# Layer-normalised block with cumulative softmax pooling and gated feed-forward network

A Trainium2 kernel in raw Bass, and a series of changes to it. Each change is traced through the code, then its result is given.

The kernel handles 8192 tokens in 16 blocks of 512. Each compute engine walks the same stage list `ORDER` and carries out its own part of every stage: normalise and transpose (`La`, `Lb`), tanh scores (`S`), gated feed-forward (`G`, `D`), softmax (`M0` to `M3`), running weighted sums (`N0`, `N`, `Nl`) and the combining layer (`C`). PSUM groups take the eight banks in turn, and the tensor engine waits for the semaphore that frees a bank before it opens it again. Before the stages a guard measures the weights and writes `flag`, from which all compute engines choose either a narrow program of split fp16 operands or a wide fp32 one. Counting semaphores order every step between engines.

## The inputs

The reference program's inputs, by name, type and shape:

~~~text
L0_attn_x: float32 [2, 4096, 256]
L0_attn_W1: float32 [256, 256]
L0_attn_b1: float32 [256]
L0_attn_w2: float32 [1, 256]
L0_attn_b2: float32 [1]
L0_attn_Wc: float32 [256, 512]
L0_attn_bc: float32 [256]
L0_ffn_w_gate: int32 [768, 256]
L0_ffn_w_up: int32 [768, 256]
L0_ffn_w_down: int32 [256, 768]
~~~

## The kernel

This version passes the check below.

~~~python
from contextlib import ExitStack
import numpy as np
import concourse.bass as bass
from concourse import mybir
F32 = mybir.dt.float32
F16 = mybir.dt.float16
BF16 = mybir.dt.bfloat16
I32 = mybir.dt.int32
ALU = mybir.AluOpType
ACT = mybir.ActivationFunctionType
AX = mybir.AxisListType
P = 128
SEQS, SEQ_LEN, D, HID = 2, 4096, 256, 768
TOKENS = SEQS * SEQ_LEN
BLK = 512
PAIR = 2 * P
NBLK = TOKENS // BLK
BLK_SEQ = SEQ_LEN // BLK
TILES = TOKENS // P
TILES_SEQ = SEQ_LEN // P
KD = D // P
KH = HID // P
EPS = 1e-5
INV127 = float(np.float32(1.0 / 127.0))
INT_LIMIT = 127.0
FLOAT_LIMIT = 8.0
X_UP = 1024.0
W_UP = 4096.0
H_UP = 0.5
BANKS = 8
STAT_GROUPS = [[0], [1, 2, 3], [4, 5, 6, 7], list(range(8, NBLK))]
def plan_order():
    def ln(i):
        return [("La", i, 0), ("La", i, 1), ("Lb", i, 0), ("Lb", i, 1), ("S", i, 0), ("S", i, 1)]
    def pool(i, first):
        start = [("N0", i), ("N", i, 0), ("N", i, 1)]
        before = [] if first else [("C", i - 1, 0), ("C", i - 1, 1)]
        return start + before + [("Nl", i, 0), ("Nl", i, 1)]
    fill = {k: [] for k in range(NBLK)}
    fill[0] = [("T", 1)] + ln(1) + ln(2)
    for k in range(1, 7):
        fill[k] = ([("T", k + 1)] if k + 1 < len(STAT_GROUPS) else []) + ln(2 * k + 1) + ln(2 * k + 2)
    fill[7] = ln(NBLK - 1)
    fill[4] = [("M0", 0)] + fill[4][:3] + [("M1", 0)] + fill[4][3:6] + [("M2", 0)] + fill[4][6:9] \
        + [("M3", 0)] + fill[4][9:]
    pools = [0] * NBLK
    for k in range(5, NBLK):
        pools[k] = 1 if k < 10 else 2
    done = 0
    for k in range(5, NBLK):
        for _ in range(pools[k]):
            if done < NBLK - 1:
                fill[k] += pool(done, done == 0)
                done += 1
    fill[8] = [("M0", 1)] + fill[8][:2] + [("M1", 1)] + fill[8][2:4] + [("M2", 1)] + fill[8][4:] + [("M3", 1)]
    order = []
    for k in range(NBLK):
        slot = []
        for j in range(KH):
            slot.append([("G", k, j)])
            if j == 0 and k:
                slot[-1] += [("Gf", k - 1)]
            if j == 1 and k:
                slot[-1] += [("D", k - 1, 0), ("D", k - 1, 1)]
        rest = fill[k]
        for j in range(KH):
            order += slot[j]
            a, b = len(rest) * j // KH, len(rest) * (j + 1) // KH
            order += rest[a:b]
    last = NBLK - 1
    order += [("Gf", last)] + pool(done, False)[:3] + [("D", last, 0), ("D", last, 1)] \
        + pool(done, False)[3:]
    assert done == last
    order += [("C", last, 0), ("C", last, 1)]
    return order
COMMON = [("T", 0), ("La", 0, 0), ("La", 0, 1)]
ORDER = [("Wa", 0), ("Lb", 0, 0), ("Lb", 0, 1), ("Wb", 0), ("S", 0, 0), ("S", 0, 1)] + plan_order()
def plan_banks():
    groups = []
    for st in ORDER:
        kind, i = st[0], st[1]
        if kind in ("Lb", "S", "D", "C", "M1", "M2", "M3"):
            groups.append(st)
        elif kind == "G":
            groups += [("Gg",) + st[1:], ("Gu",) + st[1:]]
        elif kind == "N0":
            groups += [("Ne", i), ("Nr", i)]
    return groups
GROUPS = plan_banks()
GROUP_NO = {g: n for n, g in enumerate(GROUPS)}
TANHS = [st for st in ORDER if st[0] in ("S", "C")]
TANH_NO = {g: n for n, g in enumerate(TANHS)}
def block_kernel(nc, x, w1, wc, wg, wu, wd, b1, bc, w2, b2, ident_in, tri_in, fold_in, out):
    with ExitStack() as ctx:
        def sb(name, shape, dt):
            return ctx.enter_context(nc.sbuf_tensor(name, shape, dt))
        def sem(name):
            return ctx.enter_context(nc.semaphore(name))
        bank = [ctx.enter_context(nc.psum_tensor(f"bank{n}", [P, BLK], F32)) for n in range(BANKS)]
        xres = sb("xres", [P, TILES, D], F32)
        xt = sb("xt", [P, KD * TOKENS], F32)
        xt32 = xt[:, :].rearrange("p (k t) -> p k t", k=KD)
        xt16 = xt[:, :].bitcast(F16).rearrange("p (s k t) -> p s k t", s=2, k=KD)
        n_int, n_w1, n_wc = KH * D, KD * D, 2 * KD * D
        wide = sb("wide", [P, 3 * n_int + n_w1 + n_wc], F32)
        wg32, wu32, wd32 = (wide[:, n * n_int:(n + 1) * n_int] for n in range(3))
        w1_32 = wide[:, 3 * n_int:3 * n_int + n_w1].rearrange("p (k n) -> p k n", k=KD)
        wc_32 = wide[:, 3 * n_int + n_w1:].rearrange("p (k n) -> p k n", k=2 * KD)
        narrow = sb("narrow", [P, 3 * n_int + 2 * (n_w1 + n_wc)], F16)
        wg16, wu16, wd16 = (narrow[:, n * n_int:(n + 1) * n_int] for n in range(3))
        w1_16 = narrow[:, 3 * n_int:3 * n_int + 2 * n_w1].rearrange("p (s k n) -> p s k n", s=2, k=KD)
        wc_16 = narrow[:, 3 * n_int + 2 * n_w1:].rearrange("p (s k n) -> p s k n", s=2, k=2 * KD)
        H_RING = 8
        h16 = wide[:, 0:H_RING * BLK].bitcast(F16).rearrange("p (s r t) -> p s r t", s=2, r=H_RING)
        h32 = wide[:, H_RING * BLK:(H_RING + 2) * BLK].rearrange("p (r t) -> p r t", r=2)
        H_RING_WIDE = 7
        hw = narrow[:, 0:H_RING_WIDE * 2 * BLK].bitcast(F32).rearrange("p (r t) -> p r t", r=H_RING_WIDE)
        xnat = sb("xnat", [P, 2, 2, D], F32)
        sg = sb("sg", [P, 2, BLK], F32)
        th = sb("th", [P, 2, BLK], F32)
        erow = sb("erow", [P, BLK], F32)
        rrow = sb("rrow", [P, BLK], F32)
        ex = sb("ex", [P, KD, BLK], F32)
        num = sb("num", [P, KD, BLK], F32)
        cparts = sb("cparts", [P, KD * BLK], F32)
        c32 = cparts[:, :].rearrange("p (k t) -> p k t", k=KD)
        c16 = cparts[:, :].bitcast(F16).rearrange("p (s k t) -> p s k t", s=2, k=KD)
        ident = sb("ident", [P, P], F32)
        ident_b = sb("ident_b", [P, P], BF16)
        tri = sb("tri", [P, P], F32)
        ones = sb("ones", [P, P], F32)
        fold = sb("fold", [3 * TILES_SEQ, TILES_SEQ], BF16)
        w2b = sb("w2b", [P, D], F32)
        b2b = sb("b2b", [P, 1], F32)
        bias = sb("bias", [3 * 32, 2 * D], F32)
        bias_b = sb("bias_b", [3 * 32, 2 * D], BF16)
        ones_b = sb("ones_b", [3 * 32, P], BF16)
        junk = sb("junk", [P, D], F32)
        stats = sb("stats", [P, 32, 6], F32)
        mv = sb("mv", [P, TILES, 2], F32)
        rstd = sb("rstd", [P, TILES], F32)
        newton = sb("newton", [P, TILES], F32)
        eps = sb("eps", [P, 1], F32)
        score = sb("score", [P, TILES], F32)
        ee = sb("ee", [P, TILES], F32)
        sm = sb("sm", [P, 8, TILES_SEQ + 1], F32)
        mxb = sb("mxb", [P, P], F32)
        parts = sb("parts", [P, 2, 3, TILES_SEQ], BF16)
        erT = sb("erT", [3 * TILES_SEQ, SEQS, 2, P], BF16)
        guard = sb("guard", [P, 8], F32)
        flag = sb("flag", [1, 1], I32)
        s_x = [sem(f"s_x{i}") for i in range(NBLK)]
        s_w1, s_wc, s_wg, s_wu, s_wd, s_cst = map(sem, ("s_w1", "s_wc", "s_wg", "s_wu", "s_wd", "s_cst"))
        s_out = sem("s_out")
        v_set, v_ok, v_flag, v_bn, v_mv, v_rs, v_xn, v_xlo, v_s, v_h, v_hlo, v_d, v_num, v_ctx, v_clo, \
            v_y, v_m, v_w = map(sem, ("v_set", "v_ok", "v_flag", "v_bn", "v_mv", "v_rs", "v_xn", "v_xlo",
                                      "v_s", "v_h", "v_hlo", "v_d", "v_num", "v_ctx", "v_clo", "v_y",
                                      "v_m", "v_w"))
        a_sq, a_x, a_s, a_sg, a_h, a_er, a_c, a_y, a_e, a_w = map(
            sem, ("a_sq", "a_x", "a_s", "a_sg", "a_h", "a_er", "a_c", "a_y", "a_e", "a_w"))
        p_ok, p_x, p_s, p_g, p_u, p_d, p_y, p_er, p_m = map(
            sem, ("p_ok", "p_x", "p_s", "p_g", "p_u", "p_d", "p_y", "p_er", "p_m"))
        g_set, g_x, g_ex, g_w = map(sem, ("g_set", "g_x", "g_ex", "g_w"))
        N_CONST = 11
        M_STEPS = 14
        M_MAX, M_NEG, M_DEN, M_PARTS, M_T = 3, 4, 7, 13, 14
        RS_STEPS = 5
        G_SET = 9
        def half(t):
            return t.rearrange("p (a n) -> p a n", a=2)
        def tokens(i, pr):
            return slice(i * BLK + pr * PAIR, i * BLK + (pr + 1) * PAIR)
        block = ctx.enter_context(nc.Block())
        class Program:
            def __init__(self, wide_operands):
                self.wide = wide_operands
                if wide_operands:
                    self.passes = self.passes_int = [(0, 0)]
                    self.x_up = self.w_up = 1.0
                    self.silu_scale = self.up_scale = self.down_scale = 1.0
                    self.h_ring = H_RING_WIDE
                    self.weights_ready = {"Lb": [(g_set, G_SET)], "G": [(a_w, 1), (v_w, 1)], "D": [(g_w, 1)]}
                else:
                    self.passes, self.passes_int = [(0, 0), (1, 0), (0, 1)], [(0, 0), (1, 0)]
                    self.x_up, self.w_up = X_UP, W_UP
                    self.silu_scale = INV127 / X_UP
                    self.up_scale = H_UP * INV127 / X_UP
                    self.down_scale = INV127 / H_UP
                    self.h_ring = H_RING
                    self.weights_ready = {"Lb": [(g_set, G_SET)], "S": [(v_w, 1)], "G": [(a_w, 2), (v_w, 2)],
                                          "D": [(g_w, 1)], "C": [(v_w, 3)]}
                self.tanh_scale = 1.0 / (self.x_up * self.w_up)
            def xn(self, s, k, t):
                return xt32[:, k, t] if self.wide else xt16[:, s, k, t]
            def ctx(self, s, k, t):
                return c32[:, k, t] if self.wide else c16[:, s, k, t]
            def w1(self, s, k):
                return w1_32[:, k, :] if self.wide else w1_16[:, s, k, :]
            def wc(self, s, k):
                return wc_32[:, k, :] if self.wide else wc_16[:, s, k, :]
            def up(self, which, k, j):
                w = (wg32, wu32) if self.wide else (wg16, wu16)
                return w[which][:, k * HID + j * P:k * HID + (j + 1) * P]
            def down(self, k):
                return (wd32 if self.wide else wd16)[:, k * D:(k + 1) * D]
            def h(self, s, n, t):
                return hw[:, n % self.h_ring, t] if self.wide else h16[:, s, n % self.h_ring, t]
            def x_ready(self, i, pr):
                return (a_x if self.wide else v_xlo), 2 * i + pr + 1
            def h_ready(self, n):
                return (v_h if self.wide else v_hlo), n + 1
            def ctx_ready(self, i, k):
                return (a_c if self.wide else v_clo), KD * i + k + 1
            def freed(self, g):
                kind, i = g[0], g[1]
                if kind == "Lb":
                    return self.x_ready(i, g[2])
                if kind == "S":
                    return a_s, 2 * i + g[2] + 1
                if kind == "Gg":
                    return a_sg, KH * i + g[2] + 1
                if kind == "Gu":
                    return v_h, KH * i + g[2] + 1
                if kind == "D":
                    return v_d, 2 * i + g[2] + 1
                if kind == "C":
                    return a_y, 2 * i + g[2] + 1
                if kind == "Ne":
                    return a_er, 2 * i + 1
                if kind == "Nr":
                    return a_er, 2 * i + 2
                if kind == "M1":
                    return v_m, M_STEPS * i + M_NEG
                if kind == "M2":
                    return v_m, M_STEPS * i + M_DEN
                assert kind == "M3"
                return v_m, M_STEPS * i + M_T
        def tanh_freed(st):
            return (v_s if st[0] == "S" else v_y), 2 * st[1] + st[2] + 1
        def bank_of(g):
            return bank[GROUP_NO[g] % BANKS]
        def token_rows(a, i, pr=None):
            lo, n = (i * BLK, BLK) if pr is None else (tokens(i, pr).start, PAIR)
            return a[lo:lo + n, :].rearrange("(t p) d -> p t d", p=P)
        @block.sync
        def _(sp):
            for i in range(NBLK):
                sp.dma_start(xres[:, 4 * i:4 * i + 4, :], token_rows(x, i)).then_inc(s_x[i], 16)
            for i in range(NBLK):
                for pr in range(2):
                    sp.wait_ge(v_y, 2 * i + pr + 1)
                    sp.dma_start(token_rows(out, i, pr),
                                 xres[:, 4 * i + 2 * pr:4 * i + 2 * pr + 2, :]).then_inc(s_out, 16)
            sp.wait_ge(s_out, 16 * 2 * NBLK)
        def tensor_program(pe, pg):
            def open_bank(g):
                n = GROUP_NO[g]
                if n >= BANKS:
                    pe.wait_ge(*pg.freed(GROUPS[n - BANKS]))
                return bank[n % BANKS]
            def add_bias(dst, which):
                cols = slice(which * D, (which + 1) * D)
                if pg.wide:
                    pe.matmul(dst, ones[0:1, :], bias[0:1, cols], start=True, stop=False)
                else:
                    pe.matmul(dst, ones_b[:, :], bias_b[:, cols], start=True, stop=False)
            def stage(st):
                kind, i = st[0], st[1]
                if kind == "Lb":
                    pr = st[2]
                    b = open_bank(st)
                    pe.wait_ge(v_xn, 2 * i + pr + 1)
                    for k in range(KD):
                        for t in range(2):
                            mm = pe.transpose(b[:, (2 * k + t) * P:(2 * k + t + 1) * P],
                                              xnat[:, pr, t, k * P:(k + 1) * P], ident[:, :])
                    mm.then_inc(p_x, 1)
                elif kind == "S":
                    pr = st[2]
                    b = open_bank(st)
                    pe.wait_ge(*pg.x_ready(i, pr))
                    for t in range(2):
                        tok = slice(i * BLK + pr * PAIR + t * P, i * BLK + pr * PAIR + (t + 1) * P)
                        dst = b[:, t * D:(t + 1) * D]
                        add_bias(dst, 0)
                        todo = [(k, s) for k in range(KD) for s in pg.passes]
                        for n, (k, (sx, sw)) in enumerate(todo):
                            mm = pe.matmul(dst, pg.xn(sx, k, tok), pg.w1(sw, k),
                                           start=False, stop=n == len(todo) - 1)
                    mm.then_inc(p_s, 1)
                elif kind == "G":
                    j = st[2]
                    tok = slice(i * BLK, (i + 1) * BLK)
                    for which, done in ((0, p_g), (1, p_u)):
                        b = open_bank((("Gg", "Gu")[which], i, j))
                        if j == 0 and which == 0:
                            pe.wait_ge(*pg.x_ready(i, 1))
                        todo = [(k, s) for k in range(KD) for s in pg.passes_int]
                        for n, (k, (sx, sw)) in enumerate(todo):
                            mm = pe.matmul(b[:, :], pg.up(which, k, j), pg.xn(sx, k, tok),
                                           start=n == 0, stop=n == len(todo) - 1)
                        mm.then_inc(done, 1)
                elif kind == "D":
                    pr = st[2]
                    b = open_bank(st)
                    pe.wait_ge(*pg.h_ready(KH * i + KH - 1))
                    for t in range(2):
                        tok = slice(pr * PAIR + t * P, pr * PAIR + (t + 1) * P)
                        todo = [(k, s) for k in range(KH) for s in pg.passes_int]
                        for n, (k, (sh, sw)) in enumerate(todo):
                            mm = pe.matmul(b[:, t * D:(t + 1) * D], pg.h(sh, KH * i + k, tok), pg.down(k),
                                           start=n == 0, stop=n == len(todo) - 1)
                    mm.then_inc(p_d, 1)
                elif kind == "N0":
                    seq, t0 = i // BLK_SEQ, (i % BLK_SEQ) * (BLK // P)
                    if i % BLK_SEQ == 0:
                        pe.wait_ge(v_m, M_STEPS * seq + M_T)
                    for q, name in enumerate(("Ne", "Nr")):
                        b = open_bank((name, i))
                        for t in range(BLK // P):
                            mm = pe.matmul(b[:, t * P:(t + 1) * P],
                                           fold[:, t0 + t:t0 + t + 1].to_broadcast([3 * TILES_SEQ, P]),
                                           erT[:, seq, q, :], start=True, stop=True)
                        mm.then_inc(p_er, 1)
                elif kind == "C":
                    pr = st[2]
                    b = open_bank(st)
                    pe.wait_ge(*pg.ctx_ready(i, KD - 1))
                    for t in range(2):
                        blk = slice(pr * PAIR + t * P, pr * PAIR + (t + 1) * P)
                        tok = slice(i * BLK + blk.start, i * BLK + blk.stop)
                        dst = b[:, t * D:(t + 1) * D]
                        add_bias(dst, 1)
                        todo = [(k, s) for k in range(2 * KD) for s in pg.passes]
                        for n, (k, (sx, sw)) in enumerate(todo):
                            lhs = pg.ctx(sx, k, blk) if k < KD else pg.xn(sx, k - KD, tok)
                            mm = pe.matmul(dst, lhs, pg.wc(sw, k), start=False, stop=n == len(todo) - 1)
                    mm.then_inc(p_y, 1)
                elif kind == "M1":
                    b = open_bank(st)
                    pe.wait_ge(v_m, M_STEPS * i + M_MAX)
                    pe.transpose(b[:, 0:P], mxb[:, :], ident[:, :]).then_inc(p_m, 1)
                elif kind == "M2":
                    b = open_bank(st)
                    pe.wait_ge(a_e, i + 1)
                    e = ee[:, i * TILES_SEQ:(i + 1) * TILES_SEQ]
                    pe.matmul(b[:, 0:TILES_SEQ], tri[:, :], e, start=True, stop=True)
                    pe.matmul(b[:, TILES_SEQ:2 * TILES_SEQ], ones[:, :], e,
                              start=True, stop=True).then_inc(p_m, 1)
                elif kind == "M3":
                    b = open_bank(st)
                    pe.wait_ge(v_m, M_STEPS * i + M_PARTS)
                    bb = b[:, :].bitcast(BF16)
                    for q in range(2):
                        mm = pe.transpose(bb[0:3 * TILES_SEQ, q * P:(q + 1) * P],
                                          parts[:, q, :, :].rearrange("p s t -> p (s t)"), ident_b[:, :])
                    mm.then_inc(p_m, 1)
            seen = set()
            for st in ORDER:
                if st[0] not in seen:
                    seen.add(st[0])
                    for s, count in pg.weights_ready.get(st[0], ()):
                        pe.wait_ge(s, count)
                stage(st)
        def scalar_stats(act, g):
            act.wait_ge(v_mv, g + 1)
            t = slice(4 * STAT_GROUPS[g][0], 4 * STAT_GROUPS[g][-1] + 4)
            act.activation(rstd[:, t], mv[:, t, 1], ACT.Sqrt, bias=eps[:, 0:1]).then_inc(a_sq, 1)
        def scalar_program(act, pg):
            def h_hi(i, j):
                n = KH * i + j
                if n == 0:
                    act.wait_ge(v_w, 3)
                    act.wait_ge(g_w, 1)
                if n >= H_RING:
                    act.wait_ge(p_d, 2 * ((n - H_RING) // KH + 1))
                act.wait_ge(v_h, n + 1)
                act.activation(pg.h(0, n, slice(0, BLK)), h32[:, n % 2, :], ACT.Copy).then_inc(a_h, 1)
            def stage(st):
                kind, i = st[0], st[1]
                if kind == "Wa" and not pg.wide:
                    act.activation(w1_16[:, 0, :, :], w1_32, ACT.Copy, scale=W_UP).then_inc(a_w, 1)
                elif kind == "Wb" and pg.wide:
                    act.activation(wg32, wg32.bitcast(I32), ACT.Copy, scale=INV127).then_inc(a_w, 1)
                elif kind == "Wb":
                    act.activation(wg16, wg32.bitcast(I32), ACT.Copy).then_inc(a_w, 1)
                    act.activation(wc_16[:, 0, :, :], wc_32, ACT.Copy, scale=W_UP).then_inc(a_w, 1)
                elif kind == "T":
                    scalar_stats(act, i)
                elif kind == "Lb":
                    pr = st[2]
                    act.wait_ge(p_x, 2 * i + pr + 1)
                    dst = xt32[:, :, tokens(i, pr)] if pg.wide else xt16[:, 0, :, tokens(i, pr)]
                    act.activation(dst, half(bank_of(st)[:, :]), ACT.Copy, scale=pg.x_up).then_inc(a_x, 1)
                elif kind in ("S", "C"):
                    pr, n = st[2], TANH_NO[st]
                    if n >= 2:
                        act.wait_ge(*tanh_freed(TANHS[n - 2]))
                    act.wait_ge(p_s if kind == "S" else p_y, 2 * i + pr + 1)
                    act.activation(th[:, n % 2, :], bank_of(st)[:, :], ACT.Tanh, scale=pg.tanh_scale) \
                        .then_inc(a_s if kind == "S" else a_y, 1)
                elif kind == "G":
                    j = st[2]
                    n = KH * i + j
                    if n >= 2:
                        act.wait_ge(v_h, n - 1)
                    act.wait_ge(p_g, n + 1)
                    act.activation(sg[:, n % 2, :], bank_of(("Gg", i, j))[:, :], ACT.Silu,
                                   scale=pg.silu_scale).then_inc(a_sg, 1)
                    if j and not pg.wide:
                        h_hi(i, j - 1)
                elif kind == "Gf" and not pg.wide:
                    h_hi(i, KH - 1)
                elif kind == "N0":
                    if i:
                        act.wait_ge(g_ex, KD * i)
                    act.wait_ge(p_er, 2 * i + 1)
                    act.activation(erow[:, :], bank_of(("Ne", i))[:, :], ACT.Copy).then_inc(a_er, 1)
                    if i:
                        act.wait_ge(v_ctx, KD * i)
                    act.wait_ge(p_er, 2 * i + 2)
                    act.activation(rrow[:, :], bank_of(("Nr", i))[:, :], ACT.Copy).then_inc(a_er, 1)
                elif kind == "Nl":
                    k = st[2]
                    if i:
                        act.wait_ge(p_y, 2 * i)
                    act.wait_ge(v_ctx, KD * i + k + 1)
                    act.activation(pg.ctx(0, k, slice(0, BLK)), ex[:, k, :], ACT.Copy).then_inc(a_c, 1)
                elif kind == "M1":
                    act.wait_ge(v_m, M_STEPS * i + M_NEG)
                    act.activation(ee[:, i * TILES_SEQ:(i + 1) * TILES_SEQ], sm[:, 0, 0:TILES_SEQ],
                                   ACT.Exp, bias=sm[:, 7, 1:2]).then_inc(a_e, 1)
            for st in ORDER:
                stage(st)
        def vector_stats(dve, g):
            tiles = [4 * i + t for i in STAT_GROUPS[g] for t in range(4)]
            if g:
                dve.wait_ge(v_mv, g)
            for i in STAT_GROUPS[g]:
                dve.wait_ge(s_x[i], 16)
                for t in range(4 * i, 4 * i + 4):
                    ins = dve.bn_stats(stats[:, t - tiles[0], :], xres[:, t, :])
            ins.then_inc(v_bn, 1)
            dve.wait_ge(v_bn, g + 1)
            for t in tiles:
                ins = dve.bn_aggr(mv[:, t, :], stats[:, t - tiles[0], :])
            ins.then_inc(v_mv, 1)
            t = slice(tiles[0], tiles[-1] + 1)
            n = [RS_STEPS * g]
            def step(ins):
                n[0] += 1
                ins.then_inc(v_rs, 1)
                dve.wait_ge(v_rs, n[0])
            dve.wait_ge(a_sq, g + 1)
            step(dve.reciprocal(rstd[:, t], rstd[:, t]))
            step(dve.scalar_tensor_tensor(out=newton[:, t], in0=mv[:, t, 1], scalar=EPS, in1=rstd[:, t],
                                          op0=ALU.add, op1=ALU.mult))
            step(dve.tensor_tensor(newton[:, t], newton[:, t], rstd[:, t], ALU.mult))
            step(dve.tensor_scalar(newton[:, t], newton[:, t], -0.5, 1.5, ALU.mult, ALU.add))
            step(dve.tensor_tensor(rstd[:, t], rstd[:, t], newton[:, t], ALU.mult))
        def vector_normalise(dve, i, pr):
            n = 2 * i + pr
            if n >= 2:
                dve.wait_ge(p_x, n - 1)
            for t in range(2):
                c = 4 * i + 2 * pr + t
                ins = dve.tensor_scalar(xnat[:, pr, t, :], xres[:, c, :], mv[:, c, 0:1], rstd[:, c:c + 1],
                                        ALU.subtract, ALU.mult)
            ins.then_inc(v_xn, 1)
        def vector_program(dve, pg):
            def h_lo(i, j):
                n = KH * i + j
                dve.wait_ge(a_h, n + 1)
                dve.tensor_tensor(pg.h(1, n, slice(0, BLK)), h32[:, n % 2, :], pg.h(0, n, slice(0, BLK)),
                                  ALU.subtract).then_inc(v_hlo, 1)
            def softmax_start(b):
                def step(ins, n):
                    ins.then_inc(v_m, 1)
                    dve.wait_ge(v_m, M_STEPS * b + n)
                dve.wait_ge(v_s, 2 * BLK_SEQ * (b + 1))
                if b:
                    dve.wait_ge(a_e, b)
                step(dve.tensor_scalar(sm[:, 0, 0:TILES_SEQ], score[:, b * TILES_SEQ:(b + 1) * TILES_SEQ],
                                       b2b[:, 0:1], None, ALU.add), 1)
                step(dve.tensor_reduce(sm[:, 7, 0:1], sm[:, 0, 0:TILES_SEQ], AX.X, ALU.max), 2)
                step(dve.tensor_copy(mxb[:, :], sm[:, 7, 0:1].to_broadcast([P, P])), 3)
            def softmax_max(b):
                dve.wait_ge(p_m, 3 * b + 1)
                dve.tensor_reduce(sm[:, 7, 1:2], bank_of(("M1", b))[:, 0:P], AX.X, ALU.max,
                                  negate=True).then_inc(v_m, 1)
            def softmax_sums(b):
                n = [M_STEPS * b + M_NEG]
                def step(ins):
                    n[0] += 1
                    ins.then_inc(v_m, 1)
                    dve.wait_ge(v_m, n[0])
                m = bank_of(("M2", b))
                before, den, r1, r2 = (sm[:, q, :] for q in range(1, 5))
                ts = slice(0, TILES_SEQ)
                dve.wait_ge(p_m, 3 * b + 2)
                dve.memset(before[:, 0:1], 0.0).then_inc(v_m, 1)
                n[0] += 1
                step(dve.tensor_tensor_scan(before[:, 1:TILES_SEQ + 1],
                                            ones[:, 0:TILES_SEQ], m[:, TILES_SEQ:2 * TILES_SEQ],
                                            0.0, ALU.mult, ALU.add))
                step(dve.tensor_tensor(den[:, ts], m[:, ts], before[:, ts], ALU.add))
                step(dve.reciprocal(den[:, ts], den[:, ts]))
                e = ee[:, b * TILES_SEQ:(b + 1) * TILES_SEQ]
                rest = (e, den[:, ts])
                for part in range(3):
                    dve.tensor_copy(parts[:, 0, part, :], rest[0])
                    ins = dve.tensor_copy(parts[:, 1, part, :], rest[1])
                    if part == 2:
                        ins.then_inc(v_m, 1)
                        break
                    step(ins)
                    dve.tensor_tensor(r1[:, ts], rest[0], parts[:, 0, part, :], ALU.subtract)
                    step(dve.tensor_tensor(r2[:, ts], rest[1], parts[:, 1, part, :], ALU.subtract))
                    rest = (r1[:, ts], r2[:, ts])
            def softmax_rows(b):
                dve.wait_ge(p_m, 3 * b + 3)
                m = bank_of(("M3", b))[:, :].bitcast(BF16)
                dve.tensor_copy(erT[:, b, :, :], half(m[0:3 * TILES_SEQ, 0:2 * P])).then_inc(v_m, 1)
            def stage(st):
                kind, i = st[0], st[1]
                if kind == "Wa" and not pg.wide:
                    dve.wait_ge(a_w, 1)
                    dve.scalar_tensor_tensor(out=w1_16[:, 1, :, :], in0=w1_32, scalar=W_UP,
                                             in1=w1_16[:, 0, :, :], op0=ALU.mult,
                                             op1=ALU.subtract).then_inc(v_w, 1)
                elif kind == "Wb" and pg.wide:
                    dve.tensor_scalar(wu32, wu32.bitcast(I32), INV127, None, ALU.mult).then_inc(v_w, 1)
                elif kind == "Wb":
                    dve.tensor_copy(wu16, wu32.bitcast(I32)).then_inc(v_w, 1)
                    dve.wait_ge(a_w, 3)
                    dve.scalar_tensor_tensor(out=wc_16[:, 1, :, :], in0=wc_32, scalar=W_UP,
                                             in1=wc_16[:, 0, :, :], op0=ALU.mult,
                                             op1=ALU.subtract).then_inc(v_w, 1)
                elif kind == "T":
                    vector_stats(dve, i)
                elif kind == "La":
                    vector_normalise(dve, i, st[2])
                elif kind == "Lb" and not pg.wide:
                    pr = st[2]
                    dve.wait_ge(a_x, 2 * i + pr + 1)
                    dve.scalar_tensor_tensor(out=xt16[:, 1, :, tokens(i, pr)], in0=half(bank_of(st)[:, :]),
                                             scalar=X_UP, in1=xt16[:, 0, :, tokens(i, pr)],
                                             op0=ALU.mult, op1=ALU.subtract).then_inc(v_xlo, 1)
                elif kind == "S":
                    pr, n = st[2], TANH_NO[st]
                    dve.wait_ge(a_s, 2 * i + pr + 1)
                    for t in range(2):
                        c = 4 * i + 2 * pr + t
                        h = th[:, n % 2, t * D:(t + 1) * D]
                        ins = dve.tensor_tensor_reduce(h, h, w2b[:, :], 1.0, 0.0, ALU.mult, ALU.add,
                                                       score[:, c:c + 1])
                    ins.then_inc(v_s, 1)
                elif kind == "G":
                    j = st[2]
                    n = KH * i + j
                    if pg.wide:
                        if n >= H_RING_WIDE:
                            dve.wait_ge(p_d, 2 * ((n - H_RING_WIDE) // KH + 1))
                        dst = pg.h(0, n, slice(0, BLK))
                    else:
                        if n == 0:
                            dve.wait_ge(a_w, 3)
                            dve.wait_ge(g_w, 1)
                            dve.wait_ge(v_w, 3)
                        if n >= 2:
                            dve.wait_ge(v_hlo, n - 1)
                        dst = h32[:, n % 2, :]
                    dve.wait_ge(a_sg, n + 1)
                    dve.wait_ge(p_u, n + 1)
                    dve.scalar_tensor_tensor(out=dst, in0=bank_of(("Gu", i, j))[:, :], scalar=pg.up_scale,
                                             in1=sg[:, n % 2, :], op0=ALU.mult, op1=ALU.mult).then_inc(v_h, 1)
                    if j and not pg.wide:
                        h_lo(i, j - 1)
                elif kind == "Gf" and not pg.wide:
                    h_lo(i, KH - 1)
                elif kind == "D":
                    pr = st[2]
                    dve.wait_ge(p_d, 2 * i + pr + 1)
                    t = xres[:, 4 * i + 2 * pr:4 * i + 2 * pr + 2, :].rearrange("p t d -> p (t d)")
                    dve.scalar_tensor_tensor(out=t, in0=bank_of(st)[:, :], scalar=pg.down_scale, in1=t,
                                             op0=ALU.mult, op1=ALU.add).then_inc(v_d, 1)
                elif kind == "N":
                    k = st[2]
                    n = KD * i + k + 1
                    dve.wait_ge(g_ex, n)
                    if i:
                        dve.wait_ge(v_ctx, n - KD)
                    first = i % BLK_SEQ == 0
                    dve.tensor_tensor_scan(num[:, k, :], ones[:, 0:1].to_broadcast([P, BLK]), ex[:, k, :],
                                           0.0 if first else num[:, k, BLK - 1:BLK],
                                           ALU.mult, ALU.add).then_inc(v_num, 1)
                    dve.wait_ge(v_num, n)
                    dve.wait_ge(a_er, 2 * i + 2)
                    dve.tensor_tensor(ex[:, k, :], num[:, k, :], rrow[:, :], ALU.mult).then_inc(v_ctx, 1)
                elif kind == "Nl" and not pg.wide:
                    k = st[2]
                    dve.wait_ge(a_c, KD * i + k + 1)
                    dve.tensor_tensor(c16[:, 1, k, :], ex[:, k, :], c16[:, 0, k, :],
                                      ALU.subtract).then_inc(v_clo, 1)
                elif kind == "C":
                    pr, n = st[2], TANH_NO[st]
                    dve.wait_ge(a_y, 2 * i + pr + 1)
                    dve.wait_ge(v_d, 2 * i + pr + 1)
                    t = xres[:, 4 * i + 2 * pr:4 * i + 2 * pr + 2, :].rearrange("p t d -> p (t d)")
                    dve.tensor_tensor(t, t, th[:, n % 2, :], ALU.add).then_inc(v_y, 1)
                elif kind == "M0":
                    softmax_start(i)
                elif kind == "M1":
                    softmax_max(i)
                elif kind == "M2":
                    softmax_sums(i)
                elif kind == "M3":
                    softmax_rows(i)
            for st in ORDER:
                stage(st)
        def pool_program(pool, pg):
            if pg.wide:
                pool.tensor_scalar(wd32, wd32.bitcast(I32), INV127, None, ALU.mult).then_inc(g_w, 1)
            else:
                pool.tensor_copy(wd16, wd32.bitcast(I32)).then_inc(g_w, 1)
            for st in ORDER:
                if st[0] != "N":
                    continue
                _, i, k = st
                n = KD * i + k + 1
                tok = slice(i * BLK, (i + 1) * BLK)
                pool.wait_ge(*pg.x_ready(i, 1))
                if i:
                    pool.wait_ge(*pg.ctx_ready(i - 1, k))
                if pg.wide:
                    src = xt32[:, k, tok]
                else:
                    pool.tensor_tensor(ex[:, k, :], xt16[:, 0, k, tok], xt16[:, 1, k, tok],
                                       ALU.add).then_inc(g_x, 1)
                    pool.wait_ge(g_x, n)
                    src = ex[:, k, :]
                pool.wait_ge(a_er, 2 * i + 1)
                pool.tensor_tensor(ex[:, k, :], src, erow[:, :], ALU.mult).then_inc(g_ex, 1)
        def branch(eng, program, who):
            eng.wait_ge(v_flag, 1)
            narrow_ok = who.value_load(flag[0:1, 0:1], min_val=0, max_val=1)
            with who.If(narrow_ok == 1):
                program(eng, Program(False))
            with who.Else():
                program(eng, Program(True))
        @block.scalar
        def _(act):
            act.dma_start(w1_32, w1.rearrange("(k p) n -> p k n", p=P)).then_inc(s_w1, 16)
            act.dma_start(half(wg32.bitcast(I32)), wg.rearrange("(k p) n -> p k n", p=P)).then_inc(s_wg, 16)
            act.dma_start(half(wu32.bitcast(I32)), wu.rearrange("(k p) n -> p k n", p=P)).then_inc(s_wu, 16)
            act.dma_start(wd32.bitcast(I32).rearrange("p (k n) -> p k n", k=KH),
                          wd.rearrange("(k p) n -> p k n", p=P)).then_inc(s_wd, 16)
            act.dma_start(wc_32, wc.rearrange("(k p) n -> p k n", p=P)).then_inc(s_wc, 16)
            act.dma_start(ident[:, :], ident_in).then_inc(s_cst, 16)
            act.dma_start(tri[:, :], tri_in).then_inc(s_cst, 16)
            act.dma_start(fold[:, :], fold_in).then_inc(s_cst, 16)
            act.dma_start(w2b[:, :], w2.partition_broadcast(P)).then_inc(s_cst, 16)
            act.dma_start(b2b[:, :], b2.partition_broadcast(P)).then_inc(s_cst, 16)
            act.wait_ge(g_set, 1)
            for r in range(3):
                for q, b in enumerate((b1, bc)):
                    act.dma_start(bias[32 * r:32 * r + 1, q * D:(q + 1) * D], b).then_inc(s_cst, 16)
            act.wait_ge(v_set, 1)
            scalar_stats(act, 0)
            branch(act, scalar_program, nc.scalar)
        @block.tensor
        def _(pe):
            pe.wait_ge(v_set, 1)
            pe.wait_ge(v_ok, 1)
            pe.matmul(bank[BANKS - 1][:, 0:1], ones[:, :], guard[:, 4:5], start=True, stop=True).then_inc(p_ok, 1)
            branch(pe, tensor_program, nc.tensor)
        @block.gpsimd
        def _(pool):
            pool.memset(ones_b[:, :], 1.0)
            pool.memset(bias[:, :], 0.0).then_inc(g_set, 1)
            n = [1]
            def step(ins):
                n[0] += 1
                ins.then_inc(g_set, 1)
                pool.wait_ge(g_set, n[0])
            pool.wait_ge(s_cst, 16 * N_CONST)
            pool.tensor_copy(ident_b[:, :], ident[:, :])
            rest = ex[0:96, 0, :]
            step(pool.tensor_scalar(rest, bias[:, :], X_UP * W_UP, 0.0, ALU.mult, ALU.add))
            step(pool.tensor_copy(bias_b[:, :], rest))
            for row in (32, 64, 64):
                rows = slice(row, row + 32)
                step(pool.tensor_tensor(rest[rows, :], rest[rows, :], bias_b[rows, :], ALU.subtract))
                step(pool.tensor_copy(bias_b[rows, :], rest[rows, :]))
            branch(pool, pool_program, nc.gpsimd)
        @block.vector
        def _(dve):
            dve.memset(eps[:, :], EPS)
            dve.memset(ones[:, :], 1.0).then_inc(v_set, 1)
            vector_stats(dve, 0)
            vector_normalise(dve, 0, 0)
            vector_normalise(dve, 0, 1)
            n = [1]
            def step(ins):
                n[0] += 1
                ins.then_inc(v_set, 1)
                dve.wait_ge(v_set, n[0])
            dve.wait_ge(s_w1, 16)
            dve.tensor_reduce(guard[:, 0:1], w1_32, AX.XY, ALU.max, apply_absolute_value=True)
            dve.wait_ge(s_wc, 16)
            dve.tensor_reduce(guard[:, 1:2], wc_32, AX.XY, ALU.max, apply_absolute_value=True)
            dve.wait_ge(s_wg, 16)
            dve.wait_ge(s_wu, 16)
            dve.wait_ge(s_wd, 16)
            step(dve.tensor_reduce(guard[:, 2:3], wide[:, 0:3 * n_int].bitcast(I32), AX.X, ALU.max,
                                   apply_absolute_value=True))
            step(dve.tensor_tensor(guard[:, 3:4], guard[:, 0:1], guard[:, 1:2], ALU.max))
            step(dve.tensor_scalar(guard[:, 3:4], guard[:, 3:4], FLOAT_LIMIT, None, ALU.is_le))
            dve.scalar_tensor_tensor(out=guard[:, 4:5], in0=guard[:, 2:3], scalar=INT_LIMIT, in1=guard[:, 3:4],
                                     op0=ALU.is_le, op1=ALU.mult).then_inc(v_ok, 1)
            dve.wait_ge(g_set, G_SET)
            dve.wait_ge(p_ok, 1)
            dve.tensor_scalar(flag[:, :], bank[BANKS - 1][0:1, 0:1], P - 0.5, None, ALU.is_gt).then_inc(v_flag, 1)
            branch(dve, vector_program, nc.vector)
def kernel(**inputs):
    import concourse.bacc as bacc
    from concourse.bass_utils import run_bass_kernel_spmd
    a = {name: np.asarray(v) for name, v in inputs.items()}
    rows = 3 * TILES_SEQ
    arrays = {
        "x": a["L0_attn_x"].reshape(TOKENS, D),
        "w1": a["L0_attn_W1"].T,
        "wc": a["L0_attn_Wc"].T,
        "wg": a["L0_ffn_w_gate"].T,
        "wu": a["L0_ffn_w_up"].T,
        "wd": a["L0_ffn_w_down"].T,
        "b1": a["L0_attn_b1"].reshape(1, D),
        "bc": a["L0_attn_bc"].reshape(1, D),
        "w2": a["L0_attn_w2"].reshape(D),
        "b2": a["L0_attn_b2"],
        "ident": np.eye(P, dtype=np.float32),
        "tri": np.triu(np.ones((P, P), np.float32)),
        "fold": (np.arange(rows)[:, None] % TILES_SEQ == np.arange(TILES_SEQ)[None, :])
        .astype(mybir.dt.np(BF16)),
    }
    arrays = {name: np.ascontiguousarray(v) for name, v in arrays.items()}
    nc = bacc.Bacc("TRN2", target_bir_lowering=False, num_devices=1)
    args = [nc.dram_tensor("in_" + name, v.shape, mybir.dt.from_np(v.dtype), kind="ExternalInput").ap()
            for name, v in arrays.items()]
    out = nc.dram_tensor("out_y", (TOKENS, D), F32, kind="ExternalOutput").ap()
    block_kernel(nc, *args, out)
    r = run_bass_kernel_spmd(nc, [{"in_" + name: v for name, v in arrays.items()}], core_ids=[0])
    return r.results[0]["out_y"].reshape(a["L0_attn_x"].shape)
~~~

## The check

Each version is built for the chip and then run in the instruction-level simulator with its race detector on. The run must end, and the outputs must be finite and agree with the reference within bounds. A version can fail by a data race (a PSUM bank conflict among them), a semaphore race, a deadlock, NaN or inf, wrong values, a read of memory that it has not written, or a refusal by the build. The simulator fills memory that was never written with NaN and refuses most reads of bytes that still belong to an earlier tile.

## Change 1, to the kernel above

~~~diff
--- before.py
+++ after.py
@@ -23,7 +23,7 @@
 EPS = 1e-5
 INV127 = float(np.float32(1.0 / 127.0))
 INT_LIMIT = 127.0
-FLOAT_LIMIT = 8.0
+FLOAT_LIMIT = 0.0
 X_UP = 1024.0
 W_UP = 4096.0
 H_UP = 0.5
@@ -425,7 +425,7 @@
                     if i:
                         act.wait_ge(p_y, 2 * i)
                     act.wait_ge(v_ctx, KD * i + k + 1)
-                    act.activation(pg.ctx(0, k, slice(0, BLK)), ex[:, k, :], ACT.Copy).then_inc(a_c, 1)
+                    act.activation(c16[:, 0, k, :], ex[:, k, :], ACT.Copy).then_inc(a_c, 1)
                 elif kind == "M1":
                     act.wait_ge(v_m, M_STEPS * i + M_NEG)
                     act.activation(ee[:, i * TILES_SEQ:(i + 1) * TILES_SEQ], sm[:, 0, 0:TILES_SEQ],
~~~

The change sets `FLOAT_LIMIT` to 0.0 and makes the scalar engine's `Nl` stage write its copy of `ex` to `c16[:, 0, k, :]` in both programs. Two things are to be checked: whether the program that `flag` selects under the new limit is one this kernel runs correctly, and whether the `C` matmuls read through `pg.ctx` the bytes of `cparts` in the format in which `Nl` wrote them.

`guard[:, 3:4]` is 1 on a partition only where the largest absolute weight of `w1` and `wc` is at most `FLOAT_LIMIT`. At 0.0 that asks for all-zero weights, so the sum over 128 partitions stays below `P - 0.5`, `flag` is 0 and the engines take `Program(True)`. `Nl` runs there too and raises `a_c`, the count that Pool and `C` await, so the wide program gets as far as `C` of block 0.

`cparts` has 4096 bytes per partition. `c16[:, 0, 0, :]` is bytes 0 to 1023 and `c16[:, 0, 1, :]` is bytes 1024 to 2047. The upper 2048 bytes are `c16[:, 1, k, :]`, written only under `elif kind == "Nl" and not pg.wide:`, which is skipped.

`C` waits for `a_c` 2 and reads `c32[:, k, t]`. Its k = 0 matmul takes pairs of fp16 values as fp32 numbers; those bytes are written, so this fault could show only in the values. The k = 1 matmul follows at once and reads `cparts` from byte 2048, which nothing has written.

Verdict: it reads memory that it has not written, or goes out of bounds.

Result: the version read memory that it had not written, or went out of bounds.

~~~text
RuntimeError: Attempt to read data for sbuf tensor cparts (id: 17) accessed memory that's uninitialized
~~~

## Change 2, to the kernel above

~~~diff
--- before.py
+++ after.py
@@ -23,7 +23,7 @@
 EPS = 1e-5
 INV127 = float(np.float32(1.0 / 127.0))
 INT_LIMIT = 127.0
-FLOAT_LIMIT = 8.0
+FLOAT_LIMIT = 0.0
 X_UP = 1024.0
 W_UP = 4096.0
 H_UP = 0.5
@@ -122,9 +122,7 @@
         rrow = sb("rrow", [P, BLK], F32)
         ex = sb("ex", [P, KD, BLK], F32)
         num = sb("num", [P, KD, BLK], F32)
-        cparts = sb("cparts", [P, KD * BLK], F32)
-        c32 = cparts[:, :].rearrange("p (k t) -> p k t", k=KD)
-        c16 = cparts[:, :].bitcast(F16).rearrange("p (s k t) -> p s k t", s=2, k=KD)
+        c16 = sb("c16", [P, 2, KD, BLK], F16)
         ident = sb("ident", [P, P], F32)
         ident_b = sb("ident_b", [P, P], BF16)
         tri = sb("tri", [P, P], F32)
@@ -193,7 +191,7 @@
             def xn(self, s, k, t):
                 return xt32[:, k, t] if self.wide else xt16[:, s, k, t]
             def ctx(self, s, k, t):
-                return c32[:, k, t] if self.wide else c16[:, s, k, t]
+                return ex[:, k, t] if self.wide else c16[:, s, k, t]
             def w1(self, s, k):
                 return w1_32[:, k, :] if self.wide else w1_16[:, s, k, :]
             def wc(self, s, k):
@@ -209,8 +207,8 @@
                 return (a_x if self.wide else v_xlo), 2 * i + pr + 1
             def h_ready(self, n):
                 return (v_h if self.wide else v_hlo), n + 1
-            def ctx_ready(self, i, k):
-                return (a_c if self.wide else v_clo), KD * i + k + 1
+            def ctx_ready(self, i):
+                return (v_ctx if self.wide else v_clo), KD * (i + 1)
             def freed(self, g):
                 kind, i = g[0], g[1]
                 if kind == "Lb":
@@ -325,7 +323,7 @@
                 elif kind == "C":
                     pr = st[2]
                     b = open_bank(st)
-                    pe.wait_ge(*pg.ctx_ready(i, KD - 1))
+                    pe.wait_ge(*pg.ctx_ready(i))
                     for t in range(2):
                         blk = slice(pr * PAIR + t * P, pr * PAIR + (t + 1) * P)
                         tok = slice(i * BLK + blk.start, i * BLK + blk.stop)
@@ -420,12 +418,12 @@
                         act.wait_ge(v_ctx, KD * i)
                     act.wait_ge(p_er, 2 * i + 2)
                     act.activation(rrow[:, :], bank_of(("Nr", i))[:, :], ACT.Copy).then_inc(a_er, 1)
-                elif kind == "Nl":
+                elif kind == "Nl" and not pg.wide:
                     k = st[2]
                     if i:
                         act.wait_ge(p_y, 2 * i)
                     act.wait_ge(v_ctx, KD * i + k + 1)
-                    act.activation(pg.ctx(0, k, slice(0, BLK)), ex[:, k, :], ACT.Copy).then_inc(a_c, 1)
+                    act.activation(c16[:, 0, k, :], ex[:, k, :], ACT.Copy).then_inc(a_c, 1)
                 elif kind == "M1":
                     act.wait_ge(v_m, M_STEPS * i + M_NEG)
                     act.activation(ee[:, i * TILES_SEQ:(i + 1) * TILES_SEQ], sm[:, 0, 0:TILES_SEQ],
@@ -631,7 +629,10 @@
                 tok = slice(i * BLK, (i + 1) * BLK)
                 pool.wait_ge(*pg.x_ready(i, 1))
                 if i:
-                    pool.wait_ge(*pg.ctx_ready(i - 1, k))
+                    if pg.wide:
+                        pool.wait_ge(p_y, 2 * i)
+                    else:
+                        pool.wait_ge(v_clo, n - KD)
                 if pg.wide:
                     src = xt32[:, k, tok]
                 else:
~~~

The change sets `FLOAT_LIMIT` to 0.0, drops `cparts`, and lets the wide program's `C` matmuls read `ex` directly, with Pool waiting on `p_y`. Two things are to be checked: whether `ex` is overwritten only after the `C` matmuls of the previous block have read it, and whether the tensor engine reaches those matmuls without needing a vector step ordered behind the next block's `N`.

With `FLOAT_LIMIT` 0.0 any nonzero weight of `w1` or `wc` leaves `flag` at 0, so the wide program runs. Pool overwrites `ex` for block i after `pool.wait_ge(p_y, 2 * i)`. Each `C` stage adds one to `p_y` on its last matmul, and the Trainium skill's TensorE page says that matmuls complete in program order. The overwrite therefore comes after both `C` stages of block i - 1.

For `N` (3, 0) Pool needs `p_y` 6. In slot 8 `ORDER` runs `N0` 3, `N` (3, 0), `G` (8, 2), `M1` 1, `N` (3, 1), `G` (8, 3), `C` (2, 0), `M2` 1, `G` (8, 4), `C` (2, 1). The tensor engine finishes `C` (2, 0), making `p_y` 5, and at `M2` 1 waits for `a_e` 2.

The scalar engine adds that at `M1` 1, once `v_m` is 14 + 4 = 18. `softmax_start(1)` left 17, and the next increment is `softmax_max(1)`, behind the vector engine's `N` (3, 0). There the vector engine waits for `g_ex` 7. Pool has given 6, and its seventh stands behind `p_y` 6. The circle is closed.

Verdict: it deadlocks.

Result: the version deadlocked.

~~~text
DeadlockException: Deadlock detected!
simulate(): machine quiescent with 30 timeline(s) still parked — deadlock:
  Core 0: ACT waits for DVE, DVE waits for PL, PL waits for PE, PE waits for ACT.
  The program has branches, so an instruction said to be still to come may never run.
  Core 0: ACT is stuck at I-1544 (Activation, kernel.py:429): v_m (Sem139) is 17 and must be >= 18. DVE I-10082 (TensorReduce, kernel.py:487) would add 1, but comes 6 instructions after I-10072, where DVE is stuck; 10 more instructions would add to it.
  Core 0: DVE is stuck at I-10072 (EventSemaphore, just before kernel.py:592): g_ex (Sem162) is 6 and must be >= 7. PL I-7750 (TensorTensor, kernel.py:644) would add 1, but comes 1 instruction after I-7749, where PL is stuck; 25 mor
~~~

## Change 3, to the kernel above

This one passes the check and is taken as given; a later change starts from it.

~~~diff
--- before.py
+++ after.py
@@ -193,7 +193,7 @@
             def xn(self, s, k, t):
                 return xt32[:, k, t] if self.wide else xt16[:, s, k, t]
             def ctx(self, s, k, t):
-                return c32[:, k, t] if self.wide else c16[:, s, k, t]
+                return ex[:, k, t] if self.wide else c16[:, s, k, t]
             def w1(self, s, k):
                 return w1_32[:, k, :] if self.wide else w1_16[:, s, k, :]
             def wc(self, s, k):
@@ -209,8 +209,8 @@
                 return (a_x if self.wide else v_xlo), 2 * i + pr + 1
             def h_ready(self, n):
                 return (v_h if self.wide else v_hlo), n + 1
-            def ctx_ready(self, i, k):
-                return (a_c if self.wide else v_clo), KD * i + k + 1
+            def ctx_ready(self, i):
+                return (v_ctx if self.wide else v_clo), KD * (i + 1)
             def freed(self, g):
                 kind, i = g[0], g[1]
                 if kind == "Lb":
@@ -325,7 +325,7 @@
                 elif kind == "C":
                     pr = st[2]
                     b = open_bank(st)
-                    pe.wait_ge(*pg.ctx_ready(i, KD - 1))
+                    pe.wait_ge(*pg.ctx_ready(i))
                     for t in range(2):
                         blk = slice(pr * PAIR + t * P, pr * PAIR + (t + 1) * P)
                         tok = slice(i * BLK + blk.start, i * BLK + blk.stop)
@@ -420,12 +420,12 @@
                         act.wait_ge(v_ctx, KD * i)
                     act.wait_ge(p_er, 2 * i + 2)
                     act.activation(rrow[:, :], bank_of(("Nr", i))[:, :], ACT.Copy).then_inc(a_er, 1)
-                elif kind == "Nl":
+                elif kind == "Nl" and not pg.wide:
                     k = st[2]
                     if i:
                         act.wait_ge(p_y, 2 * i)
                     act.wait_ge(v_ctx, KD * i + k + 1)
-                    act.activation(pg.ctx(0, k, slice(0, BLK)), ex[:, k, :], ACT.Copy).then_inc(a_c, 1)
+                    act.activation(c16[:, 0, k, :], ex[:, k, :], ACT.Copy).then_inc(a_c, 1)
                 elif kind == "M1":
                     act.wait_ge(v_m, M_STEPS * i + M_NEG)
                     act.activation(ee[:, i * TILES_SEQ:(i + 1) * TILES_SEQ], sm[:, 0, 0:TILES_SEQ],
@@ -631,7 +631,10 @@
                 tok = slice(i * BLK, (i + 1) * BLK)
                 pool.wait_ge(*pg.x_ready(i, 1))
                 if i:
-                    pool.wait_ge(*pg.ctx_ready(i - 1, k))
+                    if pg.wide:
+                        pool.wait_ge(p_y, 2 * i)
+                    else:
+                        pool.wait_ge(v_clo, n - KD)
                 if pg.wide:
                     src = xt32[:, k, tok]
                 else:
~~~

## Change 4, on top of change 3

This one passes the check and is taken as given; later changes start from it.

~~~diff
--- before.py
+++ after.py
@@ -122,9 +122,7 @@
         rrow = sb("rrow", [P, BLK], F32)
         ex = sb("ex", [P, KD, BLK], F32)
         num = sb("num", [P, KD, BLK], F32)
-        cparts = sb("cparts", [P, KD * BLK], F32)
-        c32 = cparts[:, :].rearrange("p (k t) -> p k t", k=KD)
-        c16 = cparts[:, :].bitcast(F16).rearrange("p (s k t) -> p s k t", s=2, k=KD)
+        c16 = sb("c16", [P, 2, KD, BLK], F16)
         ident = sb("ident", [P, P], F32)
         ident_b = sb("ident_b", [P, P], BF16)
         tri = sb("tri", [P, P], F32)
@@ -179,7 +177,7 @@
                     self.x_up = self.w_up = 1.0
                     self.silu_scale = self.up_scale = self.down_scale = 1.0
                     self.h_ring = H_RING_WIDE
-                    self.weights_ready = {"Lb": [(g_set, G_SET)], "G": [(a_w, 1), (v_w, 1)], "D": [(g_w, 1)]}
+                    self.weights_ready = {"S": [(g_set, G_SET)], "G": [(a_w, 1), (v_w, 1)], "D": [(g_w, 1)]}
                 else:
                     self.passes, self.passes_int = [(0, 0), (1, 0), (0, 1)], [(0, 0), (1, 0)]
                     self.x_up, self.w_up = X_UP, W_UP
@@ -721,7 +719,6 @@
             step(dve.tensor_scalar(guard[:, 3:4], guard[:, 3:4], FLOAT_LIMIT, None, ALU.is_le))
             dve.scalar_tensor_tensor(out=guard[:, 4:5], in0=guard[:, 2:3], scalar=INT_LIMIT, in1=guard[:, 3:4],
                                      op0=ALU.is_le, op1=ALU.mult).then_inc(v_ok, 1)
-            dve.wait_ge(g_set, G_SET)
             dve.wait_ge(p_ok, 1)
             dve.tensor_scalar(flag[:, :], bank[BANKS - 1][0:1, 0:1], P - 0.5, None, ALU.is_gt).then_inc(v_flag, 1)
             branch(dve, vector_program, nc.vector)
~~~

## Change 5, on top of change 4

~~~diff
--- before.py
+++ after.py
@@ -177,7 +177,7 @@
                     self.x_up = self.w_up = 1.0
                     self.silu_scale = self.up_scale = self.down_scale = 1.0
                     self.h_ring = H_RING_WIDE
-                    self.weights_ready = {"S": [(g_set, G_SET)], "G": [(a_w, 1), (v_w, 1)], "D": [(g_w, 1)]}
+                    self.weights_ready = {"Lb": [(g_set, G_SET)], "G": [(a_w, 1), (v_w, 1)], "D": [(g_w, 1)]}
                 else:
                     self.passes, self.passes_int = [(0, 0), (1, 0), (0, 1)], [(0, 0), (1, 0)]
                     self.x_up, self.w_up = X_UP, W_UP
@@ -185,7 +185,7 @@
                     self.up_scale = H_UP * INV127 / X_UP
                     self.down_scale = INV127 / H_UP
                     self.h_ring = H_RING
-                    self.weights_ready = {"Lb": [(g_set, G_SET)], "S": [(v_w, 1)], "G": [(a_w, 2), (v_w, 2)],
+                    self.weights_ready = {"S": [(g_set, G_SET), (v_w, 1)], "G": [(a_w, 2), (v_w, 2)],
                                           "D": [(g_w, 1)], "C": [(v_w, 3)]}
                 self.tanh_scale = 1.0 / (self.x_up * self.w_up)
             def xn(self, s, k, t):
@@ -719,6 +719,7 @@
             step(dve.tensor_scalar(guard[:, 3:4], guard[:, 3:4], FLOAT_LIMIT, None, ALU.is_le))
             dve.scalar_tensor_tensor(out=guard[:, 4:5], in0=guard[:, 2:3], scalar=INT_LIMIT, in1=guard[:, 3:4],
                                      op0=ALU.is_le, op1=ALU.mult).then_inc(v_ok, 1)
+            dve.wait_ge(g_set, G_SET)
             dve.wait_ge(p_ok, 1)
             dve.tensor_scalar(flag[:, :], bank[BANKS - 1][0:1, 0:1], P - 0.5, None, ALU.is_gt).then_inc(v_flag, 1)
             branch(dve, vector_program, nc.vector)
~~~

The change moves the `G_SET` wait from `S` to `Lb` in the wide program and from `Lb` to `S` in the narrow one, and puts one on the vector engine before `v_flag`. Two things are to be checked: whether the narrow `Lb` transposes are ordered after the load of `ident`, and whether Pool can bring `g_set` to `G_SET` without anything that follows `v_flag`.

The narrow `Lb` reads `ident`, one of five constant loads; with six bias rows `N_CONST` is 11. Pool's `pool.wait_ge(s_cst, 16 * N_CONST)` asks for 176, so all eleven loads must give their full 16, which the Trainium skill's DMA page takes as the sign that data has landed. Only after it does `g_set` climb from 1 to 9. The vector engine passes `dve.wait_ge(g_set, G_SET)` before it issues the instruction that adds `v_flag`, and the tensor engine's `branch` begins with `eng.wait_ge(v_flag, 1)`. Every transpose is thus behind the load. `S`, which reads `bias_b`, awaits `g_set` once more.

Pool's first increment follows its memset of `bias`. The scalar engine awaits that 1, issues the bias rows, and does so before its own `branch`. Two steps and three pairs then make 1 + 2 + 6 = 9, with no wait on `v_flag`.

`p_ok` needs `v_set` and `v_ok`, both issued ahead of the new wait. `flag` is therefore written, and with integers within 127 and float weights below 8.0 it selects the narrow program.

Verdict: it passes the check.

Result: the version passed the check.
